# A change to a kernel

A Trainium2 kernel in raw Bass. Each change is traced through the code before it is run; then its result is given, and at the end why.

## The inputs

From the reference program:

~~~python
kernel_name = 'mk_xattn_ffn_d1_seqx_r2_837a37'
~~~

The reference program's inputs, by name, type and shape:

~~~text
x: float32 [4, 1024, 1024]
ctx_1024: float32 [4, 1024, 512]
L0_xattn_in_proj_w: float32 [1024, 512]
L0_xattn_conv_w: float32 [1024, 4]
L0_xattn_conv_b: float32 [1024]
L0_xattn_x_proj_w: float32 [64, 1024]
L0_xattn_dt_proj_w: float32 [1024, 32]
L0_xattn_dt_proj_b: float32 [1024]
L0_xattn_A_log: float32 [1024, 16]
L0_xattn_D: float32 [1024]
L0_ffn_switch_w: float32 [8, 1048576]
L0_ffn_switch_b: float32 [8]
L0_ffn_w1: float32 [8, 64, 64]
L0_ffn_b1: float32 [8, 64]
L0_ffn_w2: float32 [8, 64, 64]
L0_ffn_b2: float32 [8, 64]
L0_ffn_w3: float32 [1024, 1024]
L0_ffn_b3: float32 [1024]
~~~

## The kernel

This version passes the check below. Parts that the changes do not touch are left out, as marked.

~~~python
from contextlib import ExitStack
import concourse.bass as bass
from concourse import mybir
F32 = mybir.dt.float32
U32 = mybir.dt.uint32
ALU = mybir.AluOpType
ACT = mybir.ActivationFunctionType
AX = mybir.AxisListType
P = 128
NB, L, DI, DM = 4, 1024, 1024, 512
T = 512
TH = L // T
TB = T // P
J = DI // P
N = 16
DR = 32
DC = 4
E = 8
HD = 64
DK = DM // P
EPS = 1e-5
PAIRS = N // 2
CH = T + DC - 1
SD = 128
QD = 128
NQ = DI // QD
B3 = 64
RA = 4
RH = 3
SLOTS = PAIRS
STEPS = TH * J
AHEAD = 10
UR = 2 * J
S, F0, F1, F2 = 0, 1, 2, 3
class Plan:
    def __init__(self, scan, old):
        self.scan, self.old = scan, old
        self.slots = [[] for _ in range(STEPS * SLOTS)]
        rows = []
        if scan:
            for st in range(STEPS):
                t = SLOTS * st
                self.add(t + 1, "v", st)
                if st % J == J - 2:
                    self.add(t + 3, "x_proj", st // J)
                self.add(t + 4, "in_proj", st)
                self.add(t + 6, "zT", st)
            for k in range(J):
                rows.append((37 + 4 * k, "ln1", k))
                self.add(40 + 4 * k, "ln1_stats", k)
            self.add(124, "ln1_rstd")
            self.add(126, "ln1_shift")
        if old:
            for k in range(TB):
                self.logits(TB + k, 4 + 5 * k, 3, rows, F0 + k % 2)
            self.add(30, "logit_sum")
            self.add(31, "route")
            for u, turned, hidden, tiles in (
                (0, [32, 34, 37, 39], 41, [59 + 9 * i // 4 for i in range(NQ)]),
                (1, [78, 80, 83, 85], 87, [105 + 9 * i // 4 for i in range(NQ)]),
            ):
                for k in range(TB):
                    rows.append((turned[k] - 4, "turn", u, k))
                    self.add(turned[k] - 1, "renorm", u, k)
                    self.add(turned[k], "turn", u, k)
                    self.add(turned[k] + 2, "turned", u, k)
                for hp in range(J):
                    self.add(hidden + 2 * hp + 2, "expert_out", u, hp)
                    self.add(hidden + 2 * hp + 4, "out_add", u, hp)
                for hp in range(J):
                    self.add(hidden + 2 * hp, "hidden", u, hp)
                    self.add(hidden + 2 * hp + 2, "gelu", u, hp)
                for i in range(NQ):
                    self.add(tiles[i - 1] if i else hidden, "w3_load", u, i)
                    self.add(tiles[i], "res_load", u, i)
                    self.add(tiles[i], "tile", u, i)
                    self.add(tiles[i] + 3, "tile_out", u, i)
        if scan:
            for k in range(TB):
                self.logits(k, 99 + 5 * k, 3, rows, F2)
        self.row = {}
        for i, (t, *what) in enumerate(sorted(rows, key=lambda r: r[0])):
            self.row[tuple(what)] = i
            self.slots[t].insert(0, ("row_load", *what))
        self.rows = len(rows)
        self.use, self.uses = {}, [0, 0, 0, 0]
        for slot in self.slots:
            for what, *args in slot:
                for name, bank in self.banks(what, args):
                    self.use[name] = (bank, self.uses[bank])
                    self.uses[bank] += 1
    def add(self, t, *what):
        self.slots[t].append(what)
    def logits(self, k, t, span, rows, bank):
        rows.append((t, "logits", k))
        self.add(t + 3, "stats", k)
        self.add(t + 3, "rstd", k)
        self.add(t + 5, "shift", k)
        self.add(t + 6, "norm", k)
        loads = DI // SD
        for i in range(loads):
            at = t + 6 + i * span // loads
            self.add(at - 2, "sw_load", k, i)
            self.add(at, "logit", k, i, bank)
        self.add(t + 7 + span, "diagonal", k)
    @staticmethod
    def banks(what, args):
        if what in ("in_proj", "x_proj", "zT", "v"):
            return [((what, *args), S)]
        if what == "logit" and args[1] == 0:
            return [(("logit", args[0]), args[2])]
        if what == "logit_sum":
            return [(("logit_sum",), F2)]
        if what in ("turn", "hidden"):
            return [((what, *args, 0), F0), ((what, *args, 1), F1)]
        if what == "expert_out":
            return [((what, *args), F2)]
        if what == "tile":
            return [((what, *args), F0 + args[1] % 2)]
        return []
FIRST, NEXT, LAST = Plan(True, False), Plan(True, True), Plan(False, True)
LEAD_USES = (AHEAD // 2 + 2, AHEAD // 2, 0, 0)
def build(nc, x, ctxT, w_inT, conv_w, conv_b, x_projT, dt_projT, dt_b, A_log, D, sw, sw_b,
          w1T, b1, w2T, b2, w3T, b3, out):
    x1_d = nc.dram_tensor("x1_scratch", (NB, L, DI), F32, kind="Internal").ap()
    bc_d = nc.dram_tensor("bc_scratch", (NB * TH + 1, 2 * N, T), F32, kind="Internal").ap()
    with ExitStack() as ctx:
        def sb(name, shape, dt=F32):
            return ctx.enter_context(nc.sbuf_tensor(name, shape, dt))
        counts = []
        def sem(name, start=0):
            s = ctx.enter_context(nc.semaphore(name))
            counts.append((s, 1 + start))
            return s
        ident = sb("ident", [P, P])
        ones = sb("ones", [P, P])
        diag = sb("diag", [P, 32])
        iota = sb("iota", [P, E])
        half = sb("half", [P, 1])
        xpw = sb("xpw", [P, J, DR + 2 * N])
        dtw = sb("dtw", [B3 + 1, DI])
        cw = sb("cw", [P, J, DC])
        cb = sb("cb", [P, J])
        Dv = sb("Dv", [P, J])
        Av = sb("Av", [P, J * N])
        b1c = sb("b1c", [P, E])
        b2c = sb("b2c", [P, E])
        swb = sb("swb", [P, E])
        ctxs = sb("ctxs", [P, DK, T])
        win = sb("win", [P, 2, DK, P])
        xpad = sb("xpad", [P, CH])
        halo = sb("halo", [P, J, DC - 1])
        cacc = sb("cacc", [P, T])
        u = sb("u", [P, UR, T])
        dtaug = sb("dtaug", [DR + 1, TH, T])
        Bb = sb("Bb", [P, N, T])
        Cb = sb("Cb", [P, N, T])
        du = sb("du", [P, T])
        delta = sb("delta", [P, 2, T])
        dA = sb("dA", [P, RA, T])
        h = sb("h", [P, 2 * RH, T])
        state = sb("state", [P, J * N])
        Dd = sb("Dd", [P, P])
        xz = sb("xz", [P, T])
        szT = sb("szT", [P, TB, P])
        xt = sb("xt", [P, TB, P])
        mv1 = sb("mv1", [P, J, 2])
        r1 = sb("r1", [P, J])
# ... lines 169 to 171 left out
        mv = sb("mv", [P, 2])
        r2 = sb("r2", [P, 2 * TB])
        nm2 = sb("nm2", [P, 2 * TB])
        sww = sb("sww", [P, 2, E, SD])
        lgm = sb("lgm", [P, E, 32])
        lgr = sb("lgr", [P, 2 * TB, E])
        rt = sb("rt", [P, 7, E])
        idx = sb("idx", [P, E], U32)
# ... lines 180 to 183 left out
        b2s = sb("b2s", [P, 1])
        xT = sb("xT", [P, J, T])
        hs = sb("hs", [P, 2, T])
        w3q = sb("w3q", [P, 2, J, QD])
        res = sb("res", [P, 2, TB, QD])
        bcs = cacc[DR:DR + 2 * N, :]
        w12 = hs[:].rearrange("p i (e f) -> p i e f", e=E)
        wt = sww[:, 0].rearrange("p e s -> p (e s)")[:, 0:E * HD].rearrange("p (e f) -> p e f", e=E)
        duB = ctx.enter_context(nc.psum_tensor("duB", [P, 3, T], F32))
        yT = ctx.enter_context(nc.psum_tensor("yT", [P, TB, P], F32))
        dense = ctx.enter_context(nc.psum_tensor("dense", [P, 4, T], F32))
# ... lines 195 to 204 left out
        experts_loaded = sem("experts_loaded")
        w3_loaded = [sem(f"w3_loaded{p}") for p in (0, 1)]
        res_loaded = [sem(f"res_loaded{p}") for p in (0, 1)]
        out_stored = [sem(f"out_stored{p}") for p in (0, 1)]
# ... lines 209 to 212 left out
        evac = [sem(f"evac{s}") for s in range(4)]
# ... lines 214 to 250 left out
        o_done = sem("o_done")
        w3_done = sem("w3_done", start=1)
        settled = sem("settled")
        CONSTS = 13
        MASKS = 3
# ... lines 256 to 259 left out
        def settle(eng):
            eng.sem_inc(settled, 1)
        def turns(eng, slot):
            for t in range(STEPS * SLOTS):
                slot(0, FIRST, t)
            with eng.Fori(1, NB) as b:
                for t in range(STEPS * SLOTS):
                    slot(b, NEXT, t)
            for t in range(STEPS * SLOTS):
                slot(NB, LAST, t)
        def count(plan, b, name):
            bank, at = plan.use[name]
            if plan is FIRST:
                return LEAD_USES[bank] + at
            return NEXT.uses[bank] * (b - 1) + (LEAD_USES[bank] + FIRST.uses[bank] + at)
        def filled_last_step(plan, b, st, what):
            if st:
                return count(plan, b, (what, st - 1)) + 1
            return NEXT.uses[S] * (b - 1) + (LEAD_USES[S] + FIRST.use[(what, STEPS - 1)][1] + 1)
        def bank_of(plan, name):
            return plan.use[name][0]
        def row_at(plan, b, what):
            i = plan.row[what]
            if plan is FIRST:
                return i % 2, J // 2 + i // 2
            return i % 2, NEXT.rows // 2 * (b - 1) + (J // 2 + FIRST.rows // 2 + i // 2)
        def late(plan, t, q):
            return t % SLOTS == q and (t >= SLOTS or plan is not FIRST) and (plan.scan or t < SLOTS)
        def chunk_block(G):
            return G // STEPS, G // J % TH, G % J
        def wrap(b):
            return b % NB
        def f_index(b, k):
            return 2 * TB * b + k
        def logit_batch(b, k):
            return b - 1 if k >= TB else b
        @block.sync
        def _(sync):
            e = sync
            def load_row(p, src):
                e.dma_start(row[:, p, :], src.rearrange("o p d -> p (o d)")).then_inc(row_loaded[p], 16)
            def load_win(G, j):
                e.dma_start(win[:, G % 2], w_inT[:, j * P:(j + 1) * P].rearrange("(k p) e -> p k e", p=P)) \
                    .then_inc(win_loaded[G % 2], 16)
            def load_ctx(b, th):
                e.dma_start(ctxs[:], ctxT[bass.ds(b, 1), :, th * T:(th + 1) * T]
                            .rearrange("o (k p) t -> p (o k) t", p=P)).then_inc(ctx_loaded, 16)
            def load_bc(c, q):
                for i, dst in ((0, Bb), (N, Cb)):
                    e.dma_start(dst[:, 2 * q:2 * q + 2, :], bc_d[bass.ds(c, 1), i + 2 * q:i + 2 * q + 2, :]
                                .rearrange("o n t -> (o n) t").partition_broadcast(P)).then_inc(bc_loaded[q], 16)
            def load_xz(b, th, j):
                e.dma_start(xz[:], x[bass.ds(b, 1), j * P:(j + 1) * P, th * T:(th + 1) * T]
                            .rearrange("o e t -> (o e) t")).then_inc(xz_loaded, 16)
# ... lines 314 to 316 left out
            with nc.allow_non_contiguous_dma(reason="small weights, once"):
                for dst, src in (
# ... lines 319 to 327 left out
                    (swb[:], sw_b.partition_broadcast(P)),
                    (dtw[B3:B3 + 1], b3.rearrange("(o d) -> o d", o=1)),
                    (dtw[0:DR], dt_projT),
                    (dtw[DR:DR + 1], dt_b),
                ):
                    e.dma_start(dst, src).then_inc(const_loaded, 16)
            for G in range(2, AHEAD + 1):
                if G <= J and G >= 1:
                    k = G - 2
                    if k >= 2:
# ... lines 338 to 353 left out
            def reload_bc(g, c, q):
                if q == 0:
                    e.wait_ge(bc_stored, 1 + 16 * (c + 1))
                    settle(e)
                e.wait_ge(duB_done, 1 + N * g + 2 * q + 2)
                settle(e)
                e.wait_ge(prod_done, 1 + 1 + PAIRS * g + q + 1)
                settle(e)
                load_bc(c, q)
            def slot(b, plan, t):
# ... lines 364 to 371 left out
                if plan.scan:
                    th, j = divmod(st, J)
                    if q == 5:
                        e.wait_ge(xin_done, 1 + g + AHEAD + 1)
                        settle(e)
                        load_win(st + AHEAD + 1, (st + AHEAD + 1) % J)
                    if q == 6 and j == J - 3:
                        e.wait_ge(xin_done, 1 + g + AHEAD + 2)
                        settle(e)
                        load_ctx(wrap(b + 1), th)
                    if q == 6 and j == J - 2:
                        e.wait_ge(evac[S], 1 + count(plan, b, ("x_proj", th)) + 1)
                        settle(e)
                        e.dma_start(bc_d[bass.ds(c + 1, 1)].rearrange("o n t -> (o n) t"), bcs) \
                            .then_inc(bc_stored, 16)
                    if j == J - 1 and q >= 2:
                        reload_bc(g, c + 1, q - 2)
                    if j == 0 and q < 2 and late(plan, t, q):
                        reload_bc(g - 1, c, PAIRS - 2 + q)
                    if q == 6:
# ... lines 392 to 395 left out
                    if q == 7:
                        e.wait_ge(zT_done, 1 + g + 1)
                        settle(e)
                        bo, th2, j2 = chunk_block(st + 1)
                        load_xz(wrap(b + 1) if bo else b, th2, j2)
                for what, *a in plan.slots[t]:
                    if what == "row_load":
                        p, filled = row_at(plan, b, tuple(a))
                        e.wait_ge(row_free[p], 1 + filled)
                        settle(e)
                        if a[0] == "ln1":
                            load_row(p, x[bass.ds(wrap(b + 1), 1), a[1] * P:(a[1] + 1) * P, :])
                        elif a[0] == "logits":
                            k = a[1]
                            e.wait_ge(x1_stored, 1 + 16 * (STEPS * b if k >= TB else STEPS * b + J))
                            settle(e)
                            load_row(p, x1_d[bass.ds(logit_batch(b, k), 1), k * P:(k + 1) * P, :])
                        else:
                            k = TB * a[1] + a[2]
                            settle(e)
                            load_row(p, x1_d[bass.ds(b - 1, 1), k * P:(k + 1) * P, :])
                    elif what == "sw_load":
                        k, i = a
                        if k == 0 and i == 0 and plan.old:
                            e.wait_ge(sel_step, 1 + 9 * b)
                            settle(e)
                        e.wait_ge(sw_used, 1 + (DI // SD) * f_index(logit_batch(b, k), k) + i)
                        settle(e)
                        e.dma_start(sww[:, i % 2], sw[:, k * P:(k + 1) * P, i * SD:(i + 1) * SD]
                                    .rearrange("e p d -> p e d")).then_inc(sww_loaded[i % 2], 16)
                    elif what == "logit_sum":
                        e.wait_ge(o_done, 1 + 2 * J * (b - 1))
                        settle(e)
                        for i, w in ((0, w1T), (1, w2T)):
                            for lo in (0, HD):
                                e.dma_start(w12[lo:lo + HD, i], w.rearrange("e r c -> r e c")) \
                                    .then_inc(experts_loaded, 16)
                    elif what == "w3_load":
                        uu, i = a
                        n = 2 * NQ * (b - 1) + NQ * uu + i
                        e.wait_ge(w3_done, 1 + n)
                        settle(e)
                        e.dma_start(w3q[:, i % 2], w3T[:, i * QD:(i + 1) * QD].rearrange("(k p) e -> p k e", p=P)) \
                            .then_inc(w3_loaded[i % 2], 16)
                    elif what == "res_load":
                        uu, i = a
                        e.wait_ge(out_stored[i % 2], 1 + 16 * (NQ * (b - 1) + NQ // 2 * uu + i // 2))
                        settle(e)
                        e.dma_start(res[:, i % 2], x1_d[bass.ds(b - 1, 1), uu * T:(uu + 1) * T, i * QD:(i + 1) * QD]
                                    .rearrange("o (k p) d -> p (o k) d", p=P)).then_inc(res_loaded[i % 2], 16)
                    elif what == "tile_out":
                        uu, i = a
                        e.wait_ge(evac[bank_of(plan, ("tile", uu, i))], 1 + count(plan, b, ("tile", uu, i)) + 1)
                        settle(e)
                        e.dma_start(out[bass.ds(b - 1, 1), uu * T:(uu + 1) * T, i * QD:(i + 1) * QD]
                                    .rearrange("o (k p) d -> p (o k) d", p=P), res[:, i % 2]) \
                            .then_inc(out_stored[i % 2], 16)
            turns(e, slot)
            for p in (0, 1):
                e.wait_ge(out_stored[p], 1 + 16 * NQ * NB)
        @block.gpsimd
        def _(pool):
# ... lines 458 to 463 left out
            def ln1_rstd(b):
                e.wait_ge(ln1_step, 1 + 3 * J * (b + 1))
                e.wait_ge(zn_done, 1 + STEPS * b)
                e.tensor_tensor(r1[:], mv1[:, :, 1], half[:, 0:1].broadcast_to([P, J]), ALU.pow).then_inc(ln1_rs, 1)
            ln1_rstd(0)
            def slot(b, plan, t):
# ... lines 470 to 490 left out
                for what, *a in plan.slots[t]:
                    if what == "rstd":
                        k = a[0]
                        f = f_index(logit_batch(b, k), k)
# ... lines 495 to 500 left out
        def _(pe):
            e = pe
            def in_proj(loads, par, bank, wait):
                e.wait_ge(win_loaded[par], 1 + 16 * loads)
                e.wait_ge(evac[bank], 1 + wait)
                for k in range(DK):
                    mm = e.matmul(dense[:, bank, :], win[:, par, k, :], ctxs[:, k, :],
                                  start=(k == 0), stop=(k == DK - 1))
                mm.then_inc(xin_done, 1)
            def x_proj(c, th, wait):
                e.wait_ge(u_done, 1 + J * (c + 1))
                e.wait_ge(evac[S], 1 + wait)
                for k in range(J):
                    mm = e.matmul(dense[0:DR + 2 * N, S, :], xpw[:, k, :], u[:, J * th + k, :],
                                  start=(k == 0), stop=(k == J - 1))
                mm.then_inc(xdbl_done, 1)
            def before_softplus(c, th, j, wait):
                e.wait_ge(dtrows_done, 1 + c + 1)
                e.wait_ge(evac[S], 1 + wait)
                e.matmul(dense[:, S, :], dtw[0:DR + 1, j * P:(j + 1) * P], dtaug[:, th, :], start=True, stop=True) \
                    .then_inc(v_done, 1)
            def sum_pair(g, q):
                e.wait_ge(prod_done, 1 + 1 + PAIRS * g + q + 1)
                for i in (0, 1):
                    for k in range(TB):
                        mm = e.matmul(yT[:, k, :], h[:, 2 * (q % RH) + i, k * P:(k + 1) * P], ident[:],
                                      is_transpose=True, start=False, stop=(q == PAIRS - 1 and i == 1),
                                      skip_group_check=True)
                mm.then_inc(prod_summed, 1)
            e.wait_ge(ctx_loaded, 1 + 16)
            for G in range(J):
# ... lines 532 to 540 left out
            def slot(b, plan, t):
# ... lines 542 to 546 left out
                for what, *a in plan.slots[t]:
                    name = (what, *a)
                    if what == "in_proj":
                        if (st + AHEAD) % J == 0:
                            e.wait_ge(ctx_loaded, 1 + 16 * (TH * b + (st + AHEAD) // J + 1))
                        in_proj(STEPS // 2 * b + (st + AHEAD) // 2 + 1, (st + AHEAD) % 2, S, count(plan, b, name))
                    elif what == "x_proj":
                        x_proj(c + 1, 1 - th, count(plan, b, name))
                    elif what == "zT":
                        e.wait_ge(zn_done, 1 + g + 1)
                        e.wait_ge(evac[S], 1 + count(plan, b, name))
                        for k in range(TB):
                            mm = e.transpose(dense[:, S, k * P:(k + 1) * P], xz[:, k * P:(k + 1) * P], ident[:])
                        mm.then_inc(zT_done, 1)
                    elif what == "v":
                        bo, th2, j2 = chunk_block(st + 1)
                        before_softplus(TH * (b + bo) + th2, th2, j2, count(plan, b, name))
                    elif what == "logit":
                        k, i, bank = a
                        f = f_index(logit_batch(b, k), k)
                        if i == 0:
                            e.wait_ge(norm_done, 1 + f + 1)
                            e.wait_ge(evac[bank], 1 + count(plan, b, ("logit", k)))
                        e.wait_ge(sww_loaded[i % 2], 1 + 16 * (f * (DI // SD // 2) + i // 2 + 1))
                        p = row_at(plan, b, ("logits", k))[0]
                        for n in range(SD // 32):
                            lo = i * SD + 32 * n
                            mm = e.matmul(dense[32 * n:32 * n + 32, bank, 0:32 * E], row[:, p, lo:lo + 32],
                                          sww[:, i % 2, :, 32 * n:32 * n + 32],
                                          start=(i == 0), stop=(i == DI // SD - 1))
                        mm.then_inc(sw_used, 1)
                    elif what == "logit_sum":
                        e.wait_ge(lgr_done, 1 + 2 * TB * b)
                        e.wait_ge(evac[F2], 1 + count(plan, b, name))
                        for k in range(2 * TB):
                            mm = e.matmul(dense[:, F2, 0:E], ones[:], lgr[:, k, :], start=(k == 0),
                                          stop=(k == 2 * TB - 1))
                        mm.then_inc(lg_done, 1)
                    elif what == "turn":
                        uu, k = a
                        f = 2 * TB * (b - 1) + TB * uu + k
                        p = row_at(plan, b, name)[0]
                        e.wait_ge(renorm_done, 1 + f + 1)
                        for i in (0, 1):
                            e.wait_ge(evac[F0 + i], 1 + count(plan, b, (*name, i)))
                            for n in range(J // 2):
                                d = (J // 2) * i + n
                                mm = e.transpose(dense[:, F0 + i, n * P:(n + 1) * P], row[:, p, d * P:(d + 1) * P],
                                                 ident[:])
                            mm.then_inc(tr_done, 1)
                    elif what == "hidden":
                        uu, hp = a
                        if hp == 0:
                            e.wait_ge(sel_step, 1 + 9 * b)
                            for i in (0, 1):
                                last = ("turn", uu, TB - 1, i)
                                e.wait_ge(evac[F0 + i], 1 + count(plan, b, last) + 1)
                        for i in (0, 1):
                            e.wait_ge(evac[F0 + i], 1 + count(plan, b, (*name, i)))
                            e.matmul(dense[:, F0 + i, :], w1s[HD * i:HD * i + HD].rearrange("p k f -> p (k f)"),
                                     xT[HD * i:HD * i + HD, hp, :], start=True, stop=True).then_inc(hid_done, 1)
                    elif what == "expert_out":
                        uu, hp = a
                        for i in (0, 1):
                            e.wait_ge(evac[F0 + i], 1 + count(plan, b, ("hidden", uu, hp, i)) + 1)
                        e.wait_ge(evac[F2], 1 + count(plan, b, name))
                        for i in (0, 1):
                            mm = e.matmul(dense[HD * i:HD * i + HD, F2, :], w2s[:], hs[:, i, :],
                                          start=True, stop=True)
                        mm.then_inc(o_done, 1)
                    elif what == "tile":
                        uu, i = a
                        bank = bank_of(plan, name)
                        if i == 0:
                            e.wait_ge(evac[F2], 1 + count(plan, b, ("expert_out", uu, J - 1)) + 1)
                        e.wait_ge(w3_loaded[i % 2], 1 + 16 * (NQ * (b - 1) + NQ // 2 * uu + i // 2 + 1))
                        e.wait_ge(evac[bank], 1 + count(plan, b, name))
                        for k in range(TB):
                            part = dense[:, bank, k * QD:(k + 1) * QD]
                            e.matmul(part, ones[B3:B3 + 1, :], dtw[B3:B3 + 1, i * QD:(i + 1) * QD],
                                     start=True, stop=False)
                            for d in range(J):
                                mm = e.matmul(part, xT[:, d, k * P:(k + 1) * P], w3q[:, i % 2, d, :],
                                              start=False, stop=(d == J - 1))
                        mm.then_inc(w3_done, 1)
                if plan.scan:
                    if q == 1:
                        e.wait_ge(yg_done, 1 + g)
                        e.wait_ge(Dd_done, 1 + g + 1)
                        for k in range(TB):
                            e.matmul(yT[:, k, :], u[:, st, k * P:(k + 1) * P], Dd[:], start=(k == 0), stop=False,
                                     skip_group_check=True)
                    if q >= 1:
                        sum_pair(g, q - 1)
            turns(e, slot)
        @block.scalar
        def _(act):
            e = act
            e.wait_ge(const_loaded, 1 + 16 * CONSTS)
            e.activation(Av[:], Av[:], ACT.Exp).then_inc(a_ready, 1)
            def pad(G, bank):
                e.wait_ge(conv_step, 1 + 6 * G)
                e.wait_ge(xin_done, 1 + 1 + G + 1)
                e.copy(xpad[:, DC - 1:CH], dense[:, bank, :]).then_inc(evac[bank], 1)
            def silu_u(G, slot_u):
                e.wait_ge(conv_step, 1 + 6 * G + 5)
                e.activation(u[:, slot_u, :], cacc[:], ACT.Silu).then_inc(u_done, 1)
            def split_rows(c, th):
                e.wait_ge(xdbl_done, 1 + c + 1)
                e.copy(dtaug[0:DR, th, :], dense[0:DR, S, :]).then_inc(dtrows_done, 1)
                e.copy(bcs, dense[DR:DR + 2 * N, S, :]).then_inc(evac[S], 1)
            def softplus_a(g, p):
                e.wait_ge(v_done, 1 + g + 1)
                e.activation(delta[:, p, :], dense[:, S, :], ACT.Abs).then_inc(sp_step, 1)
                e.wait_ge(sp_step, 1 + 3 * g + 1)
                e.activation(delta[:, p, :], delta[:, p, :], ACT.Exp, scale=-1.0).then_inc(sp_step, 1)
            def softplus_b(g, p):
                e.wait_ge(sp_step, 1 + 3 * g + 2)
                e.activation(delta[:, p, :], delta[:, p, :], ACT.Ln, bias=1.0).then_inc(sp_step, 1)
            def exp_ln_table():
                e.preload_act_table_set("natural_log_exp_and_others")
            for G in range(J):
                pad(G, G % 2)
                silu_u(G, G)
            split_rows(0, 0)
            for G in range(J, AHEAD):
                pad(G, G % 2)
                silu_u(G, G)
            e.wait_ge(masks, 1 + MASKS)
            softplus_a(0, 0)
            softplus_b(0, 0)
            e.wait_ge(a_ready, 3)
            def slot(b, plan, t):
                st, q = divmod(t, SLOTS)
                g, c = STEPS * b + st, TH * b + st // J
                if late(plan, t, 2):
# ... lines 683 to 686 left out
                    e.wait_ge(zT_done, 1 + g)
                    e.activation(szT[:].rearrange("p k e -> p (k e)"), dense[:, S, :], ACT.Silu) \
                        .then_inc(evac[S], 1)
                    exp_ln_table()
                if plan.scan:
                    th, j = divmod(st, J)
                    if q == 0:
                        e.wait_ge(prod_summed, 1 + PAIRS * g + 1)
                        e.activation(Dd[:], ident[:], ACT.Copy, scale=Dv[:, j:j + 1]).then_inc(Dd_done, 1)
                        if plan is FIRST and st == 0:
                            e.wait_ge(evac[S], 1 + LEAD_USES[S])
                        else:
                            e.wait_ge(evac[S], 1 + filled_last_step(plan, b, st, "v"))
                    for n in (2 * q, 2 * q + 1):
# ... lines 701 to 709 left out
                    if q == 4:
                        softplus_a(g + 1, (st + 1) % 2)
                        softplus_b(g + 1, (st + 1) % 2)
                    if q == 6 and j == J - 2:
                        split_rows(c + 1, 1 - th)
                    if q == 7:
                        pad(g + AHEAD, S)
                for what, *a in plan.slots[t]:
                    name = (what, *a)
                    if what == "norm":
                        k = a[0]
                        f = f_index(logit_batch(b, k), k)
                        p = row_at(plan, b, ("logits", k))[0]
                        e.wait_ge(nm_done, 1 + f + 1)
                        e.activation(row[:, p, :], row[:, p, :], ACT.Identity, scale=r2[:, k:k + 1],
                                     bias=nm2[:, k:k + 1]).then_inc(norm_done, 1)
                    elif what == "route":
                        e.wait_ge(route_step, 1 + 5 * (b - 1) + 2)
                        e.activation(rt[:, 1, :], rt[:, 0, :], ACT.Exp, bias=rt[:, 6, 0:1],
                                     accum_out=rt[:, 6, 1:2]).then_inc(pexp_done, 1)
                    elif what == "renorm":
                        uu, k = a
                        f = 2 * TB * (b - 1) + TB * uu + k
                        p, filled = row_at(plan, b, ("turn", uu, k))
                        e.wait_ge(row_loaded[p], 1 + 16 * (filled + 1))
                        e.activation(row[:, p, :], row[:, p, :], ACT.Identity, scale=r2[:, TB * uu + k:TB * uu + k + 1],
                                     bias=nm2[:, TB * uu + k:TB * uu + k + 1]).then_inc(renorm_done, 1)
                    elif what == "turned":
                        uu, k = a
                        f = 2 * TB * (b - 1) + TB * uu + k
                        for i in (0, 1):
                            e.wait_ge(tr_done, 1 + 2 * f + i + 1)
                            e.wait_ge(w3_done, 1 + 1 + 2 * NQ * (b - 1) + NQ * uu)
                            e.copy(xT[:, (J // 2) * i:(J // 2) * (i + 1), k * P:(k + 1) * P],
                                   dense[:, F0 + i, :].rearrange("p (d t) -> p d t", t=P)).then_inc(evac[F0 + i], 1)
                    elif what == "gelu":
                        uu, hp = a
# ... lines 747 to 750 left out
                        for i in (0, 1):
                            e.wait_ge(hid_done, 1 + 2 * n + i + 1)
                            e.activation(hs[:, i, :], dense[:, F0 + i, :], ACT.Gelu, bias=b1s[:]) \
                                .then_inc(evac[F0 + i], 1)
                        if plan.scan:
                            exp_ln_table()
            turns(e, slot)
        @block.vector
        def _(dve):
            e = dve
            e.memset(ones[:], 1.0).then_inc(masks, 1)
            e.memset(half[:, 0:1], -0.5).then_inc(masks, 1)
            e.memset(dtaug[DR:DR + 1], 1.0).then_inc(masks, 1)
# ... lines 764 to 773 left out
            def conv_a(G, bank, evacs, th, j, stored):
# ... lines 775 to 777 left out
                if th == 0:
                    e.memset(xpad[:, 0:DC - 1], 0.0).then_inc(conv_step, 1)
                else:
                    e.tensor_copy(xpad[:, 0:DC - 1], halo[:, j, :]).then_inc(conv_step, 1)
                e.wait_ge(evac[bank], 1 + evacs)
# ... lines 783 to 786 left out
            def tap(G, k, j):
                e.wait_ge(conv_step, 1 + 6 * G + DC - k)
                e.scalar_tensor_tensor(out=cacc[:], in0=xpad[:, k:k + T], scalar=cw[:, j, k:k + 1], in1=cacc[:],
                                       op0=ALU.mult, op1=ALU.add).then_inc(conv_step, 1)
            def conv_b(G, j):
                tap(G, 1, j)
                tap(G, 0, j)
                e.tensor_copy(halo[:, j, :], xpad[:, T:CH]).then_inc(conv_step, 1)
                e.wait_ge(conv_step, 1 + 6 * G + 6)
            def ln1_stats(b, k, p, filled):
                n = 3 * J * b + 3 * k
                e.wait_ge(row_loaded[p], 1 + 16 * (filled + 1))
                e.bn_stats(bst[:, 0, :], row[:, p, 0:T]).then_inc(ln1_step, 1)
                e.bn_stats(bst[:, 1, :], row[:, p, T:DI]).then_inc(row_free[p], 1)
                e.wait_ge(ln1_step, 1 + n + 1)
                e.wait_ge(row_free[p], 1 + filled + 1)
                settle(e)
                e.bn_aggr(mv1[:, k, :], bst[:].rearrange("p a b -> p (a b)")).then_inc(ln1_step, 1)
                e.wait_ge(ln1_step, 1 + n + 2)
                e.tensor_scalar(mv1[:, k, 1:2], mv1[:, k, 1:2], EPS, None, ALU.add).then_inc(ln1_step, 1)
                e.wait_ge(ln1_step, 1 + n + 3)
            def ln1_shift(b):
                e.wait_ge(ln1_rs, 1 + b + 1)
                e.scalar_tensor_tensor(out=nm1[:], in0=mv1[:, :, 0], scalar=-1.0, in1=r1[:], op0=ALU.mult,
                                       op1=ALU.mult).then_inc(ln1_done, 1)
                e.wait_ge(ln1_done, 1 + b + 1)
            def softplus_c(g, p, waits):
                e.wait_ge(sp_step, 1 + 3 * g + 3)
                e.scalar_tensor_tensor(out=delta[:, p, :], in0=dense[:, S, :], scalar=0.0, in1=delta[:, p, :],
                                       op0=ALU.max, op1=ALU.add).then_inc(evac[S], 1)
                e.wait_ge(evac[S], 1 + waits + 1)
            for G in range(AHEAD):
                evacs = G // 2 + 1 + (1 if G >= J and G % 2 == 0 else 0)
                conv_a(G, G % 2, evacs, G // J, G % J, 16 * (G // J))
                conv_b(G, G % J)
                if G >= 2:
                    ln1_stats(0, G - 2, G % 2, (G - 2) // 2)
            ln1_shift(0)
            softplus_c(0, 0, AHEAD // 2 + 1)
            def slot(b, plan, t):
                st, q = divmod(t, SLOTS)
                g, c = STEPS * b + st, TH * b + st // J
                th, j = divmod(st, J)
                if plan.scan and late(plan, t, 0):
                    conv_b(g - 1 + AHEAD, (st - 1 + AHEAD) % J)
                if late(plan, t, 2):
# ... lines 833 to 835 left out
                for what, *a in plan.slots[t]:
                    name = (what, *a)
                    if what == "stats":
                        k = a[0]
                        f = f_index(logit_batch(b, k), k)
                        p, filled = row_at(plan, b, ("logits", k))
                        e.wait_ge(row_loaded[p], 1 + 16 * (filled + 1))
                        for i in (0, 1):
# ... lines 844 to 848 left out
                        e.tensor_scalar(mv[:, 1:2], mv[:, 1:2], EPS, None, ALU.add).then_inc(mv_step, 1)
                    elif what == "shift":
                        k = a[0]
                        f = f_index(logit_batch(b, k), k)
# ... lines 853 to 855 left out
                        e.wait_ge(nm_done, 1 + f + 1)
                    elif what == "diagonal":
                        k = a[0]
                        f = f_index(logit_batch(b, k), k)
                        bank = bank_of(plan, ("logit", k))
                        e.wait_ge(sw_used, 1 + 1 + (DI // SD) * (f + 1))
                        p, filled = row_at(plan, b, ("logits", k))
                        e.sem_inc(row_free[p], 1)
                        e.tensor_tensor(lgm[:], dense[:, bank, 0:32 * E].rearrange("p (e i) -> p e i", i=32),
                                        diag[:].unsqueeze(1).broadcast_to([P, E, 32]), ALU.mult) \
                            .then_inc(evac[bank], 1)
                        e.wait_ge(evac[bank], 1 + count(plan, b, ("logit", k)) + 1)
                        e.tensor_reduce(lgr[:, k, :], lgm[:], AX.X, ALU.add).then_inc(lgr_done, 1)
                        e.wait_ge(lgr_done, 1 + f + 1)
                    elif what == "turned":
                        f = 2 * TB * (b - 1) + TB * a[0] + a[1]
                        e.wait_ge(tr_done, 1 + 2 * f + 2)
                        e.sem_inc(row_free[row_at(plan, b, ("turn", *a))[0]], 1)
                    elif what == "route":
                        route(b, count(plan, b, ("logit_sum",)))
                    elif what == "out_add":
                        uu, hp = a
                        e.wait_ge(o_done, 1 + 2 * J * (b - 1) + J * uu + hp + 1)
                        e.scalar_tensor_tensor(out=xT[:, hp, :], in0=dense[:, F2, :], scalar=b2s[:], in1=xT[:, hp, :],
                                               op0=ALU.add, op1=ALU.add).then_inc(evac[F2], 1)
                    elif what == "tile_out":
                        uu, i = a
                        bank = bank_of(plan, ("tile", uu, i))
                        e.wait_ge(w3_done, 1 + 1 + 2 * NQ * (b - 1) + NQ * uu + i + 1)
                        e.wait_ge(res_loaded[i % 2], 1 + 16 * (NQ * (b - 1) + NQ // 2 * uu + i // 2 + 1))
                        e.tensor_tensor(res[:, i % 2], dense[:, bank, :].rearrange("p (k d) -> p k d", d=QD),
                                        res[:, i % 2], ALU.add).then_inc(evac[bank], 1)
                    elif what == "ln1_stats":
                        ln1_stats(b + 1, a[0], *row_at(plan, b, ("ln1", a[0])))
                    elif what == "ln1_shift":
                        ln1_shift(b + 1)
                if not plan.scan:
                    return
                if q == SLOTS - 1:
                    conv_a(g + AHEAD, S, count(plan, b, ("in_proj", st)) + 1, (st + AHEAD) // J % TH, (st + AHEAD) % J,
                           16 * (c + 2))
                def bank(n):
                    return (N * st + n) % 3
                def times_b(n):
                    e.wait_ge(h_done, 1 + RA - 1 + N * g + (0 if st == 0 and n == 0 else n - 2))
                    if j == 0 and n % 2 == 0:
                        e.wait_ge(bc_loaded[n // 2], 1 + 32 * (c + 1))
                    e.tensor_tensor(duB[:, bank(n), :], du[:], Bb[:, n, :], ALU.mult).then_inc(duB_done, 1)
# ... lines 904 to 907 left out
                for n in (2 * q, 2 * q + 1):
# ... lines 909 to 912 left out
                    if n % 2 == 0:
                        e.wait_ge(prod_summed, 1 + PAIRS + PAIRS * g + (q - RH + 1 if q >= RH else min(q - 1, 0)))
                    if th:
                        e.wait_ge(saved, 1 + PAIRS * (J * (b + 1)))
                    e.tensor_tensor_scan(h[:, 2 * (q % RH) + n % 2, :], dA[:, n % RA, :], duB[:, bank(n), :],
                                         state[:, j * N + n:j * N + n + 1] if th else 0.0, ALU.mult, ALU.add) \
                        .then_inc(h_done, 1)
                if q == SLOTS // 2:
                    softplus_c(g + 1, (st + 1) % 2, count(plan, b, ("v", st)))
            def route(b, before):
                r, n = 5 * (b - 1), 9 * (b - 1)
                e.wait_ge(lg_done, 1 + b)
                e.tensor_tensor(rt[:, 0, :], dense[:, F2, 0:E], swb[:], ALU.add).then_inc(evac[F2], 1)
                e.wait_ge(evac[F2], 1 + before + 1)
                settle(e)
                e.max(rt[:, 4, :], rt[:, 0, :]).then_inc(route_step, 1)
# ... lines 929 to 972 left out
def kernel(**inputs):
# ... lines 974 to 977 left out
    def get(name):
        return _np.asarray(inputs[name])
    laid = {
        "x": get("x"),
# ... lines 982 to 998 left out
    }
    nc = _bacc.Bacc("TRN2", target_bir_lowering=False, num_devices=1)
    arrays, args = {}, []
    for name, a in laid.items():
        a = _np.ascontiguousarray(a)
        arrays[f"in_{name}"] = a
        args.append(nc.dram_tensor(f"in_{name}", a.shape, _mybir.dt.from_np(a.dtype), kind="ExternalInput").ap())
    args.append(nc.dram_tensor("out_0", (NB, L, DI), _mybir.dt.float32, kind="ExternalOutput").ap())
# ... lines 1007 to 1010 left out
~~~

## The check

Each version is built for the chip and then run in the instruction-level simulator with its race detector on. The run must end, and the outputs must be finite and agree with the reference within bounds. A version can fail by a data race, a semaphore race, a deadlock, NaN or inf, wrong values, a read of memory that it has not written, or a refusal by the build. The simulator fills memory that was never written with NaN and refuses most reads of bytes that still belong to an earlier tile.

## Change 1, to the kernel above

~~~diff
--- before.py
+++ after.py
@@ -52,12 +52,12 @@
             self.add(126, "ln1_shift")
         if old:
             for k in range(TB):
-                self.logits(TB + k, 4 + 5 * k, 3, rows, F0 + k % 2)
-            self.add(30, "logit_sum")
-            self.add(31, "route")
+                self.logits(TB + k, [4, 5, 16, 21][k], 9 + 5 * k, 3, rows, F0 + k % 2)
+            self.add(32, "logit_sum")
+            self.add(33, "route")
             for u, turned, hidden, tiles in (
-                (0, [32, 34, 37, 39], 41, [59 + 9 * i // 4 for i in range(NQ)]),
-                (1, [78, 80, 83, 85], 87, [105 + 9 * i // 4 for i in range(NQ)]),
+                (0, [34, 36, 39, 41], 43, 61),
+                (1, [80, 82, 85, 87], 89, 107),
             ):
                 for k in range(TB):
                     rows.append((turned[k] - 4, "turn", u, k))
@@ -71,13 +71,15 @@
                     self.add(hidden + 2 * hp, "hidden", u, hp)
                     self.add(hidden + 2 * hp + 2, "gelu", u, hp)
                 for i in range(NQ):
-                    self.add(tiles[i - 1] if i else hidden, "w3_load", u, i)
-                    self.add(tiles[i], "res_load", u, i)
-                    self.add(tiles[i], "tile", u, i)
-                    self.add(tiles[i] + 3, "tile_out", u, i)
+                    at = [tiles + 9 * (TB * i + k) // 16 for k in range(TB)]
+                    self.add(at[0] - 2, "w3_load", u, i)
+                    self.add(at[0], "res_load", u, i)
+                    for k in range(TB):
+                        self.add(at[k], "tile", u, i, k)
+                    self.add(at[-1] + 2, "tile_out", u, i)
         if scan:
             for k in range(TB):
-                self.logits(k, 99 + 5 * k, 3, rows, F2)
+                self.logits(k, 100 + 5 * k, 104 + 5 * k, 3, rows, F2)
         self.row = {}
         for i, (t, *what) in enumerate(sorted(rows, key=lambda r: r[0])):
             self.row[tuple(what)] = i
@@ -91,18 +93,18 @@
                     self.uses[bank] += 1
     def add(self, t, *what):
         self.slots[t].append(what)
-    def logits(self, k, t, span, rows, bank):
-        rows.append((t, "logits", k))
-        self.add(t + 3, "stats", k)
-        self.add(t + 3, "rstd", k)
-        self.add(t + 5, "shift", k)
-        self.add(t + 6, "norm", k)
+    def logits(self, k, load, t, span, rows, bank):
+        rows.append((load, "logits", k))
+        self.add(t, "stats", k)
+        self.add(t, "rstd", k)
+        self.add(t + 2, "shift", k)
+        self.add(t + 3, "norm", k)
         loads = DI // SD
         for i in range(loads):
-            at = t + 6 + i * span // loads
+            at = t + 3 + i * span // loads
             self.add(at - 2, "sw_load", k, i)
             self.add(at, "logit", k, i, bank)
-        self.add(t + 7 + span, "diagonal", k)
+        self.add(t + 4 + span, "diagonal", k)
     @staticmethod
     def banks(what, args):
         if what in ("in_proj", "x_proj", "zT", "v"):
@@ -115,8 +117,8 @@
             return [((what, *args, 0), F0), ((what, *args, 1), F1)]
         if what == "expert_out":
             return [((what, *args), F2)]
-        if what == "tile":
-            return [((what, *args), F0 + args[1] % 2)]
+        if what == "tile" and args[2] == 0:
+            return [(("tile", *args[:2]), F0 + args[1] % 2)]
         return []
 FIRST, NEXT, LAST = Plan(True, False), Plan(True, True), Plan(False, True)
 LEAD_USES = (AHEAD // 2 + 2, AHEAD // 2, 0, 0)
@@ -615,20 +617,21 @@
                                           start=True, stop=True)
                         mm.then_inc(o_done, 1)
                     elif what == "tile":
-                        uu, i = a
-                        bank = bank_of(plan, name)
-                        if i == 0:
-                            e.wait_ge(evac[F2], 1 + count(plan, b, ("expert_out", uu, J - 1)) + 1)
-                        e.wait_ge(w3_loaded[i % 2], 1 + 16 * (NQ * (b - 1) + NQ // 2 * uu + i // 2 + 1))
-                        e.wait_ge(evac[bank], 1 + count(plan, b, name))
-                        for k in range(TB):
-                            part = dense[:, bank, k * QD:(k + 1) * QD]
-                            e.matmul(part, ones[B3:B3 + 1, :], dtw[B3:B3 + 1, i * QD:(i + 1) * QD],
-                                     start=True, stop=False)
-                            for d in range(J):
-                                mm = e.matmul(part, xT[:, d, k * P:(k + 1) * P], w3q[:, i % 2, d, :],
-                                              start=False, stop=(d == J - 1))
-                        mm.then_inc(w3_done, 1)
+                        uu, i, k = a
+                        bank = bank_of(plan, ("tile", uu, i))
+                        if k == 0:
+                            if i == 0:
+                                e.wait_ge(evac[F2], 1 + count(plan, b, ("expert_out", uu, J - 1)) + 1)
+                            e.wait_ge(w3_loaded[i % 2], 1 + 16 * (NQ * (b - 1) + NQ // 2 * uu + i // 2 + 1))
+                            e.wait_ge(evac[bank], 1 + count(plan, b, ("tile", uu, i)))
+                        part = dense[:, bank, k * QD:(k + 1) * QD]
+                        e.matmul(part, ones[B3:B3 + 1, :], dtw[B3:B3 + 1, i * QD:(i + 1) * QD],
+                                 start=True, stop=False)
+                        for d in range(J):
+                            mm = e.matmul(part, xT[:, d, k * P:(k + 1) * P], w3q[:, i % 2, d, :],
+                                          start=False, stop=(d == J - 1))
+                        if k == TB - 1:
+                            mm.then_inc(w3_done, 1)
                 if plan.scan:
                     if q == 1:
                         e.wait_ge(yg_done, 1 + g)
~~~

### Trace

1. The hunks in order.
 - H1: logits of the old block (k=4..7) get a separate row-load slot, `[4, 5, 16, 21][k]`, and a work slot `9 + 5 * k`; `logit_sum` moves 30 to 32, `route` 31 to 33; `turned` lists become [34,36,39,41] and [80,82,85,87]; `hidden` becomes 43 and 89. Touches `row`, `row_loaded`, `row_free`, the bank use order of F0..F2.
 - H2: each tile is split into four `("tile", u, i, k)` entries; `w3_load` at `at[0] - 2`, `tile_out` at `at[-1] + 2`; scan logits load at `100 + 5 * k` and work from `104 + 5 * k`. Touches `w3q`, `res`, F0/F1, `row`.
 - H3: `logits(k, load, t, ...)` shifts its offsets to the new base. Touches `sww`, `lgm`, `lgr`.
 - H4: `banks` counts one use per tile, at k=0, named `("tile", u, i)`.
 - H5: the PE tile branch does one k per entry; waits at k=0, `w3_done` at k=3.

2. Offsets of `logits`. For k=4: stats 9, shift 11, norm 12, logit loads at `12 + i*3//8` = 12,12,12,13,13,13,14,14, `sw_load` at 10..12, diagonal at 9+4+3=16. The old numbers were row 4, stats 7, norm 10, diagonal 14. All work events move two slots later, consistently for every engine. The diagonals for k=4..7 fall at 16,21,26,31 and `logit_sum` at 32 waits `lgr_done`, so the order holds.

3. Row loads at 4, 5, 16, 21. Is each row buffer free in time? In NEXT these are indices 0..3, so p=0,1,0,1. Index 2 (slot 16) waits for index 0, freed by the vector's diagonal at slot 16; index 3 (slot 21) waits for index 1's diagonal at slot 21. Before slot 16 the vector needs rows loaded at 4 and 5, and the `sww` loads for k=4 issued by slot 12, all earlier on sync. Before slot 21 it needs the row from slot 16 (stats at 19) and `sww` for k=5, issued by 17. Sync pauses, but what it waits for does not lie behind it.

4. Scan logits in FIRST and NEXT: loads at 100,105,110,115, diagonals at 111,116,121,126. The load at 110 waits for the diagonal at 111, and the load at 115 for the one at 116. Stats at 109 use the load from 105; stats at 114 use the load from 110; the `sww` loads of k=1 are issued at 110..112, after the paused row load of 110 but needed only by logit entries from 112 on. The vector's slot 111 depends on `sw_used` for k=0, whose last `sw_load` is at 107. No cycle arises here.

5. The full row list of NEXT must be numbered, because parity and fill counts come from `sorted(rows, key=lambda r: r[0])`. Logits: 4,5,16,21 are indices 0..3. Turn rows for u=0 sit at `turned[k] - 4` = 30,32,35,37. The ln1 rows sit at `37 + 4 * k` = 37,41,...,65. So `("turn", 0, 3)` and `("ln1", 0)` now share slot 37; before the change the turn row was at 35. Which gets the lower index?

6. `sorted` is stable and the scan part appends ln1 rows first (`rows.append((37 + 4 * k, "ln1", k))`), ahead of the turn rows. Indices: turn(0,0)=4, turn(0,1)=5, turn(0,2)=6, ln1 0=7, turn(0,3)=8, ln1 1=9. Parities: turn(0,2) p=0, ln1 0 p=1, turn(0,3) p=0. Does the issue order agree with the numbering? The loop does `self.slots[t].insert(0, ("row_load", *what))` in index order, so ln1 0 goes to the front first, then turn(0,3) goes in front of it. Sync therefore issues turn(0,3) and only afterwards ln1 0, reversed against the indices.

7. What does sync wait for at slot 37? `p, filled = row_at(plan, b, tuple(a))` then `e.wait_ge(row_free[p], 1 + filled)`. For b=1, turn(0,3): p=0, filled = 0 + J//2 + FIRST.rows//2 + 8//2 = 4+6+4 = 14, so the wait is `row_free[0] >= 15`. The lead frees 4 on p=0 (ln1 of block 0), FIRST frees 6, and NEXT's indices 0,2,4,6 must supply the other four. From the initial 1, index 0 (diagonal, slot 16) gives 12, index 2 (diagonal, slot 26) gives 13, index 4 (turned(0,0), slot 36) gives 14, index 6 gives 15. Index 6 is turn(0,2), freed on the vector queue by `e.sem_inc(row_free[row_at(plan, b, ("turn", *a))[0]], 1)` in the `turned` entry at slot 39+2 = 41.

8. Can the vector reach slot 41 while sync stands at slot 37? At slot 40 it has `self.add(40 + 4 * k, "ln1_stats", k)` with k=0, calling `ln1_stats(b + 1, a[0], *row_at(plan, b, ("ln1", a[0])))`. Index 7 gives p=1, filled = 4+6+3 = 13, and the first line is `e.wait_ge(row_loaded[p], 1 + 16 * (filled + 1))`, that is 225. Each `load_row` adds 16, so this needs the fourteenth load on p=1. Thirteen are issued before it (4 lead, 6 in FIRST, indices 1,3,5), reaching 209. The fourteenth is ln1 0 itself, behind the turn(0,3) load on sync.

9. Could another increment break it? `row_loaded[1]` is raised by `load_row` in the printed slot code, and every row load in the plan passes through that branch. The printed releases of `row_free[0]` are `diagonal`, `turned` and `ln1_stats`; the remaining ln1 rows of p=0 come after vector slot 40. Parts of slot are left out, but the counting of step 7 balances exactly with the printed frees. The vector queue is strict FIFO by the Trainium skill's PSUM page, so slot 41 cannot overtake the blocked wait of slot 40. The cycle is closed: sync at 37 needs vector 41, vector 40 needs the next sync load.

10. Would the old timing have had it? There turn(0,3) was alone at 35, its predecessor on p=0, turn(0,1) or turn(0,2) by parity, was freed at 39 at the latest, before vector slot 40, and ln1 0 came at 37 as a separate later load. Correction: indices then were 4..7 for turns, so turn(0,3) was p=1 with predecessor turn(0,1), freed at 36. Either way no cycle.

11. Remaining places, briefly. Turn rows for u=1 are at 76,78,81,83, with no ties with ln1 (last 65) or logits (100). Tiles at u=0, i=0: slots 61,61,62,62; `expert_out` of hp=7 at 59 and `out_add` at 61, with the `evac[F2]` wait kept at i=0, k=0. `w3_done` still rises once per tile, after the k=3 chain on PE; matmuls complete in program order, as the Trainium skill's tensor engine page states. `bank_of(plan, ("tile", uu, i))` finds the name that `banks` makes, and the `tile_out` sites use that name as well. These close.

12. Weighing: the new tile code holds on the printed lines. The tie at slot 37 happens in every iteration of the `Fori` body, first at b=1, on every schedule, because it lies in the queues' program order. Sync waits at `row_free[0] >= 15`, vector at `row_loaded[1] >= 225`, and neither can advance. The forecast is a deadlock in the first NEXT block, before any output of that block is stored.

Verdict before the run: it deadlocks (chance of passing: 3 in 100).

### Result

The version deadlocked.

~~~text
DeadlockException: Deadlock detected!
simulate(): machine quiescent with 12 timeline(s) still parked — deadlock:
  Core 0: SP waits for DVE, DVE waits for SP.
  The program has branches, so an instruction said to be still to come may never run.
  Core 0: SP is stuck at I-1080 (EventSemaphore, just before kernel.py:302): row_free0 (Sem157) is 14 and must be >= 15. DVE I-16677 (EventSemaphore, just before kernel.py:867) adds 1 on each pass of its loop, and DVE is stuck in that loop at I-17423; 17 more instructions would add to it.
  Core 0: DVE is stuck at I-17423 (BNStats, kernel.py:802): row_loaded1 (Sem117) is 209 and must be >= 225. SP I-734 (DMACopy, kernel.py:302) adds 16 on each pass of its loop, and SP is stuck in that loop at I-1080; 17 more instructions would add to it.
  Core 0: PE is stuck at I-7039 (Matmult, kernel.py:522): evac0 (Sem131) is 72 and must be >= 73. ACT I-11655 (Activation, kernel.py:691) adds 1 on each pass of its loop, and ACT is stuck in that loop at I-12277; 50 more instructions would add to it.
  Core 0: PL is stuck at I-3626 (EventSemaphore, just before kernel.py:484): h_done (Sem1
~~~

## Trying a fix

Steps 6 to 8 found this fault: SP's row_free0 at 14 of 15 is the turn(0,3) load at slot 37, and DVE's row_loaded1 at 209 of 225 is `ln1_stats` at slot 40. The ln1 rows and statistics kept their slots when the turns moved two later.

~~~diff
--- before.py
+++ after.py
@@ -47,6 +47,6 @@
                 self.add(t + 6, "zT", st)
             for k in range(J):
-                rows.append((37 + 4 * k, "ln1", k))
-                self.add(40 + 4 * k, "ln1_stats", k)
+                rows.append((39 + 4 * k, "ln1", k))
+                self.add(42 + 4 * k, "ln1_stats", k)
             self.add(124, "ln1_rstd")
             self.add(126, "ln1_shift")
~~~

turn(0,3) becomes index 7 and waits for vector slot 38. ln1 0 becomes index 8 at slot 39 and waits for slot 41, before its statistics at 42; ln1 1 at 43 waits for slot 43, before 46. The last ln1 row is at 67, clear of the turns at 76, and row counts stay. The risks are left-out work in the new slots and a fault in the tile schedule that the deadlock hid; the printed orders close. Chance of passing: 87 in 100.

The patched version passed the check.

The pass confirms that moving ln1 loads and statistics two slots closes the cycle in the simulator; the patched version was not run on a chip. The patch cures the fault, keeps the whole change and adds no wait. It gives up only two slots of lead on the ln1 work, in FIRST too. The two moved lines were not tested singly. `self.slots[t].insert(0, ("row_load", *what))` still reverses any future tie and could be mended there.

## Why change 1 failed

The rule comes from the code: two blocking waits on two queues deadlock where each one's only supplier follows the other wait in program order. Before the change, turn(0,3) was index 7 at slot 35 and ln1 0 index 8 at slot 37; the buffer that ln1 0 needed was freed at slot 39, before its statistics at 40. A chip would hang too (not run): the Trainium skill's page on debugging hangs lists unsatisfiable semaphore waits as a cause.

The trace in hindsight. The forecast was right, and steps 6 to 8 decided it.

Step 10 first says "its predecessor on p=0"; the value is index 7, p=1, predecessor turn(0,1), freed at 36, as the same step then corrects.

Step 9's ground, "The vector queue is strict FIFO", covers engine instructions, while the release is a `sem_inc`. What holds it back in the run is the unmet `row_loaded1` wait itself, at which DVE is stuck; the waits inside `ln1_stats` that need its own earlier increments, such as `e.wait_ge(ln1_step, 1 + n + 1)`, stand before it too. The conclusion stands.

The patched version keeps the early row loads, split tiles and scan logits of steps 2 to 4 and 11, so its pass settles those doubts for the simulator.

To carry over. When a change moves entries in a static slot plan, look for two loads that now share a slot, and compare the order that numbers them (buffer parity, fill count) with the order that issues them. Then check that each wait's supplier does not lie behind a consumer blocked on a later load of the same queue.
